# A change to a kernel

A Trainium2 kernel in raw Bass. Each change is traced through the code before it is run; then its result is given, and at the end why.

## The inputs

The reference program's inputs, by name, type and shape:

~~~text
x: float32 [8, 128, 512]
ctx_4096: float32 [8, 128, 512]
mask_BxSxS2_ff1: float32 [8, 128, 128]
L0_attn_Wq: float32 [512, 512]
L0_attn_bq: float32 [512]
L0_attn_Wk: float32 [512, 512]
L0_attn_bk: float32 [512]
L0_attn_Wv: float32 [512, 512]
L0_attn_bv: float32 [512]
L0_attn_Wo: float32 [512, 512]
L0_attn_bo: float32 [512]
L0_xattn_wq: float32 [512, 4096]
L0_xattn_wk: float32 [512, 1024]
L0_xattn_wv: float32 [512, 1024]
L0_xattn_wo: float32 [4096, 512]
L0_ffn_gate_qweight: int32 [64, 1376]
L0_ffn_gate_scales: float16 [4, 1376]
L0_ffn_gate_zeros: int32 [4, 172]
L0_ffn_up_qweight: int32 [64, 1376]
L0_ffn_up_scales: float16 [4, 1376]
L0_ffn_up_zeros: int32 [4, 172]
L0_ffn_down_qweight: int32 [172, 512]
L0_ffn_down_scales: float16 [11, 512]
L0_ffn_down_zeros: int32 [11, 64]
~~~

## The kernel

This version passes the check below. Parts that the changes do not touch are left out, as marked.

~~~python
from contextlib import ExitStack
import numpy as np
import concourse.bass as bass
from concourse import mybir
ALU = mybir.AluOpType
ACT = mybir.ActivationFunctionType
AX_X = mybir.AxisListType.X
F32 = mybir.dt.float32
F16 = mybir.dt.float16
BF16 = mybir.dt.bfloat16
I32 = mybir.dt.int32
U16 = mybir.dt.uint16
P = 128
NB, S, D = 8, 128, 512
# ... lines 15 to 18 left out
BH = HALF // S
# ... lines 20 to 23 left out
INTER, GS, PACK = 1376, 128, 8
NI = -(-INTER // P)
# ... lines 26 to 29 left out
E_W = 8
# ... lines 31 to 35 left out
E_I = 3
# ... lines 37 to 42 left out
ORDER = ([(0, 0), (1, 0), (0, 1), (1, 1)] + [(g, h) for g in range(2, G - 2) for h in range(NHALF)]
# ... lines 44 to 46 left out
STEPS = len(ORDER) * BH
# ... lines 48 to 67 left out
ROPES = [f for f, (_, kind, _) in enumerate(FILLS) if kind in "qk"]
BLOCK_OF = {(g, h): n for n, (g, h) in enumerate(ORDER)}
def fills_at(t):
    return [f for f, fill in enumerate(FILLS) if fill[0] == t]
def find_fill(kind, *what):
    return FILLS.index(next(f for f in FILLS if f[1] == kind and f[2] == what))
def ropes_before(f):
    return sum(1 for r in ROPES if r < f)
def first_fill(g):
    return min(f for f, (_, kind, what) in enumerate(FILLS) if kind in "kvq" and ORDER[what[0]][0] == g)
def last_fill(g):
    return max(f for f, (_, kind, what) in enumerate(FILLS) if kind in "kvq" and ORDER[what[0]][0] == g)
def last_merge(g):
    return BH * BLOCK_OF[(g, NHALF - 1)] + BH - 1
def masked_late(v):
    return sum(1 for f in fills_at(T0 + v) if FILLS[f][1] in "kvq") == 2
MASKED_LATE = [v for v in range(STEPS) if masked_late(v)]
# ... lines 85 to 100 left out
APPLY_SLOT = {(0, b): FILLS[find_fill("o", b)][0] + 1 for b in range(NB)}
APPLY_SLOT.update({(1, b): T0 + BH * (BLOCK_OF[(G - 1, b // BH)]) + b % BH + 5 for b in range(NB)})
LATE_TURN = {APPLY_SLOT[(1, b)] + 1: b for b in range(BH, NB)}
GATE_UP = ([(i, 0) for i in range(4)] + [(i, 1) for i in range(4)]
           + [(i, h) for i in range(4, NI) for h in range(NHALF)])
GU_POS = {ih: n for n, ih in enumerate(GATE_UP)}
EARLY_GU = {END - 2: [0], END: [1], END + 2: [2], END + 4: [3]}
CODES_SLOT = {0: T0 + 48, 1: T0 + 50, 2: T0 + 53, 3: T0 + 57, 4: T0 + 62}
WEIGHTS_SLOT = {0: T0 + 50, 1: T0 + 52, 2: T0 + 56, 3: T0 + 61}
# ... lines 110 to 115 stand in the diff
    with ExitStack() as ctx:
        def sem(name):
            return ctx.enter_context(nc.semaphore(name))
        def sb(name, shape, dt, stack=ctx):
            return stack.enter_context(nc.sbuf_tensor(name, shape, dt))
        bank = [ctx.enter_context(nc.psum_tensor(f"bank{i}", [P, 512], F32)) for i in range(8)]
        res = sb("res", [P, NB, D], F32)
        aTh = sb("aTh", [P, NK, T], F16)
        aTl = sb("aTl", [P, NK, T], F16)
        prob = sb("prob", [P, 2, 512], F32)
        pT = sb("pT", [P, 2, 2, 512], F16)
# ... lines 127 to 131 left out
        mbias = sb("mbias", [P, NB, S], BF16)
        bcol = sb("bcol", [P, 3, NK], F32)
        bcols = sb("bcols", [P, 3, NK], F32)
        cosq = sb("cosq", [P, S], F32)
        sinq = sb("sinq", [P, S], F32)
        cosk = sb("cosk", [P, S], F32)
        sink = sb("sink", [P, S], F32)
# ... lines 139 to 148 left out
        def at(kb, name, shape, dt):
            with ExitStack() as place:
                if kb:
                    sb(f"under_{name}", [P, int(kb * 512)], F16, place)
                return sb(name, shape, dt, place)
        qstk = at(0, "qstk", [P, 2, 4, HALF], F16)
        kstk = at(8, "kstk", [P, 2, 2, 4, HALF], F16)
        q1h, q1l = at(24, "q1h", [P, HALF], F16), at(25, "q1l", [P, HALF], F16)
        k1h, k1l = at(26, "k1h", [P, HALF], F16), at(27, "k1l", [P, HALF], F16)
        v1h = at(28, "v1h", [P, 2, BH, HC, HD1 + 1], F16)
        v1l = at(30.25, "v1l", [P, 2, BH, HC, HD1], F16)
        onrm = at(32.25, "onrm", [P, 2, P], F32)
        oTh, oTl = at(33.5, "oTh", [P, NK, T], F16), at(41.5, "oTl", [P, NK, T], F16)
        woTh, woTl = at(49.5, "woTh", [P, NK, D], F16), at(53.5, "woTl", [P, NK, D], F16)
        xs = [at(57.5, "xs0", [P, NK, HALF], F32), at(65.5, "xs1", [P, NK, HALF], F32)]
        w1s = [at(73.5, "w1s0", [P, 3, NK, P], F32), at(65.5, "w1s1", [P, 3, NK, P], F32)]
        w1h = [at(kb, f"w1h{c}", [P, 3, NK, P], F16) for c, kb in enumerate((79.5, 85.5, 155.5, 119.5))]
        w1l = [at(kb, f"w1l{c}", [P, 3, NK, P], F16) for c, kb in enumerate((82.5, 88.5, 158.5, 127.5))]
        qkf = at(91.5, "qkf", [P, 2, HALF], F32)
        woTs = at(95.5, "woTs", [P, NK, D], F32)
        mask_f = at(103.5, "mask_f", [P, NB, S], F32)
        bo_bc = at(107.5, "bo_bc", [P, D], F32)
        tri_f = at(109.5, "tri_f", [P, P], F32)
        tz, ts = at(110, "tz", [NR, D // PACK], I32), at(110.25, "ts", [NR, D], F16)
        znb = at(111.25, "znb", [NR, D], I32)
        z1, sw = at(113.25, "z1", [NR, D], F16), at(114.25, "sw", [NR, D], F16)
        cTh, cTl = at(139.5, "cTh", [P, NK, T], F16), at(147.5, "cTl", [P, NK, T], F16)
        xqs = at(57.5, "xqs", [P, NK, QH * DK], F32)
        xks, xvs = at(65.5, "xks", [P, NK, DK], F32), at(67.5, "xvs", [P, NK, DK], F32)
        xqh, xql = at(115.5, "xqh", [P, 2, NK, QH * DK], F16), at(123.5, "xql", [P, 2, NK, QH * DK], F16)
        xkh, xkl = at(131.5, "xkh", [P, 2, NK, DK], F16), at(133.5, "xkl", [P, 2, NK, DK], F16)
        xvh, xvl = at(135.5, "xvh", [P, 2, NK, DK], F16), at(137.5, "xvl", [P, 2, NK, DK], F16)
        rcos, rsin = at(79.5, "rcos", [P, 2, HALF], F32), at(83.5, "rsin", [P, 2, HALF], F32)
        rot = at(87.5, "rot", [P, 2, HALF], F32)
        q2h, q2l = at(0, "q2h", [P, 2, QH, HALF], F16), at(8, "q2l", [P, 2, QH, HALF], F16)
        k2h, k2l = at(91.5, "k2h", [P, 2, HALF], F16), at(93.5, "k2l", [P, 2, HALF], F16)
        v2h, v2l = at(95.5, "v2h", [P, 2, BH, DK], F16), at(97.5, "v2l", [P, 2, BH, DK], F16)
        xos = at(99.5, "xos", [P, QH, D], F32)
        xoh, xol = at(107.5, "xoh", [P, 2, QH, D], F16), at(69.5, "xol", [P, 2, QH, D], F16)
        pn = at(16, "pn", [P, 2, 2, 512], F16)
        o2h, o2l = at(20, "o2h", [P, 2, QH, S], F16), at(22, "o2l", [P, 2, QH, S], F16)
        qst = at(24, "qst", [P, 2, 3 * D], U16)
        tst = at(30, "tst", [P, 2, 2, 3 * D], F16)
        nib = at(42, "nib", [P, 3 * D], U16)
        dif = at(45, "dif", [P, 2, 3 * D], F16)
        deq = at(51, "deq", [P, 2, 3 * D], F32)
        wg_at = (63, 155.5, 99.5, 103.5)
# ... lines 196 to 203 stand in the diff
        sig, gated = at(79.5, "sig", [P, 2, HALF], F32), at(83.5, "gated", [P, 2, HALF], F32)
        yh = at(4, "yh", [P, 2, D], F16)
        early_in, table_in, res_in, wo1_in, codes_tab_in = (
            sem("early_in"), sem("table_in"), sem("res_in"), sem("wo1_in"), sem("codes_tab_in"))
        w1_in, ctx_in, x_in = sem("w1_in"), [sem("ctx_in0"), sem("ctx_in1")], [sem(f"x_in{k}") for k in range(NK)]
        x_late, w1_first, bias_in = sem("x_late"), [sem(f"w1_first{i}") for i in range(6)], sem("bias_in")
        first_hi, first_lo, idle_zero, idle_done = sem("first_hi"), sem("first_lo"), sem("idle_zero"), sem("idle_done")
        xT_hi, xT_lo, cT_hi, cT_lo = sem("xT_hi"), sem("xT_lo"), sem("cT_hi"), sem("cT_lo")
        consts_ready, mask_ready, res_ready, zeroed, power_set = (
            sem("consts_ready"), sem("mask_ready"), sem("res_ready"), sem("zeroed"), sem("power_set"))
        scaled_bias, wo1_hi, wo1_ready = sem("scaled_bias"), sem("wo1_hi"), sem("wo1_ready")
        w1_hi, w1_lo = sem("w1_hi"), sem("w1_lo")
        piece_scaled, piece_hi = sem("piece_scaled"), sem("piece_hi")
        k1_psum, q1_psum, v1_psum = sem("k1_psum"), sem("q1_psum"), sem("v1_psum")
        k1_f32, q1_f32, v1_hi, v1_lo = sem("k1_f32"), sem("q1_f32"), sem("v1_hi"), sem("v1_lo")
        qk_hi, qk_lo = sem("qk_hi"), sem("qk_lo")
        k1_out, q1_out, stack_in = sem("k1_out"), sem("q1_out"), [sem("stack_in0"), sem("stack_in1")]
        s_psum, nmax_done, ebias_done, exp_done = sem("s_psum"), sem("nmax_done"), sem("ebias_done"), sem("exp_done")
        t_psum, pT_hi, pT_lo = sem("t_psum"), sem("pT_hi"), sem("pT_lo")
        pv_done, rden_done, onrm_done, oT_psum = sem("pv_done"), sem("rden_done"), sem("onrm_done"), sem("oT_psum")
        oT_hi, oT_lo = sem("oT_hi"), sem("oT_lo")
        ln_sum, ln_stat, ln_aggr, ln_ve, ln_rs, ln_out = (
            sem("ln_sum"), sem("ln_stat"), sem("ln_aggr"), sem("ln_ve"), sem("ln_rs"), sem("ln_out"))
        xt_hi, late_psum, late_hi, late_lo = sem("xt_hi"), sem("late_psum"), sem("late_hi"), sem("late_lo")
        xq_in, xkv_in, xo_in = sem("xq_in"), sem("xkv_in"), sem("xo_in")
        xq_hi, xq_lo, xo_hi, xo_lo = sem("xq_hi"), sem("xq_lo"), sem("xo_hi"), sem("xo_lo")
        fill_psum, fill_free, rope_rot, rope_hi, rope_lo = (
            sem("fill_psum"), sem("fill_free"), sem("rope_rot"), sem("rope_hi"), sem("rope_lo"))
        v2_hi = sem("v2_hi")
        c_masked = sem("c_masked")
        c_s, c_nmax, c_ebias, c_exp = sem("c_s"), sem("c_nmax"), sem("c_ebias"), sem("c_exp")
        c_dens, c_rden, c_pnrm, c_pn_hi, c_pn_lo = sem("c_dens"), sem("c_rden"), sem("c_pnrm"), sem("c_pn_hi"), sem("c_pn_lo")
        c_pT_in = [sem("c_pT_in0"), sem("c_pT_in1")]
        c_pv, c_o_hi, c_o_lo, c_wo, c_acc = sem("c_pv"), sem("c_o_hi"), sem("c_o_lo"), sem("c_wo"), sem("c_acc")
        tab_step, tab_ready, tab_out, codes_in = sem("tab_step"), sem("tab_ready"), sem("tab_out"), [sem("codes_in0"), sem("codes_in1")]
        f_nib, f_dif, f_deq, f_whi, f_wlo, f_dlo = (
# ... lines 240 to 245 stand in the diff
            pe.matmul(out_ap, ah, bl, start=False, stop=False)
            return pe.matmul(out_ap, al, bh, start=False, stop=last)
        def rope_out(f):
            _, kind, what = FILLS[f]
            if kind == "k":
                return k2h[:, what[0] % 2, :], k2l[:, what[0] % 2, :]
            return q2h[:, what[0] % 2, what[1], :], q2l[:, what[0] % 2, what[1], :]
        def block_cols(n):
            half = ORDER[n][1]
            return slice(half * HALF, (half + 1) * HALF)
        def batch_of(v):
            return ORDER[v // BH][1] * BH + v % BH
        def proj_bank(j, which):
# ... lines 259 to 264 stand in the diff
        @block.sync
        def _(sp):
            def load_w1(c):
                sp.wait_ge(w1_lo, 3 if c == 2 else 3 * c)
                for i, w in enumerate((wkT, wqT, wvT)):
                    sp.dma_start(w1s[0][:, i, :, :], w.rearrange("(k p) n -> p k n", p=P)[:, :, c * P:(c + 1) * P]).then_inc(w1_in, 16)
            def keep_rows(j, first, done, counted):
# ... lines 272 to 274 left out
                for i, src in enumerate((k1h, k1l) if first == 0 else (q1h, q1l)):
                    sp.dma_start(stack_d[j % 2, first + i], src[:, :]).then_inc(done, 16)
            def keep_first_keys():
                sp.wait_ge(first_lo, 1)
                for i, src in enumerate((k1h, k1l)):
                    sp.dma_start(stack_d[0, i], src[:, :]).then_inc(k1_out, 16)
            def bring_keys(j):
# ... lines 282 to 284 left out
                for slot, part in enumerate((0, 1, 0)):
                    for side in range(2):
                        rows = slice(slot * ROWS + side * HD1, slot * ROWS + (side + 1) * HD1)
                        sp.dma_start(kstk[rows, j % 2, side, :, :],
                                     stack_d[j % 2, part].rearrange("(p s d) t -> s d p t", s=2, d=HD1)[side]
                                     ).then_inc(stack_in[j % 2], 16)
            def stack_rows(j):
# ... lines 292 to 297 left out
                for slot, part in enumerate((2, 2, 3)):
                    sp.dma_start(qstk[slot * ROWS:(slot + 1) * ROWS, j % 2, :, :],
                                 stack_d[j % 2, part].rearrange("(p r) t -> r p t", r=ROWS)).then_inc(stack_in[j % 2], 16)
# ... lines 301 to 311 left out
            def load_o(g):
                if g == 0:
                    sp.wait_ge(wo1_ready, NK)
                    sp.wait_ge(mask_ready, 1)
                    sp.wait_ge(res_ready, NB)
# ... lines 317 to 319 left out
            def turn_probabilities(v):
# ... lines 321 to 323 left out
                else:
                    sp.wait_ge(pv_done, STEPS1)
                sp.dma_start_transpose(pT[:, v % 2, :, :].rearrange("p c (h q) -> p (c h) q", q=S),
                                       pn[:, v % 2, :, :].rearrange("p c k -> p (c k)")).then_inc(c_pT_in[v % 2], 16)
            def load_codes(i):
                if i == 0:
# ... lines 330 to 339 stand in the diff
            def load_ctx(half):
                sp.dma_start(xs[half][:, :, :],
                             ctxT.rearrange("(k p) t -> p k t", p=P)[:, :, half * HALF:(half + 1) * HALF]).then_inc(ctx_in[half], 16)
            load_first_w1(0, 0, wkT)
            for k in range(NK):
                sp.dma_start(xs[0][:, k, :], xT[k * P:(k + 1) * P, 0:HALF]).then_inc(x_in[k], 16)
            load_first_w1(0, 1, wqT)
            load_first_w1(0, 2, wvT)
            for i, w in enumerate((wkT, wqT, wvT)):
# ... lines 349 to 365 left out
            sp.dma_start(bo_bc[:, :], bo.partition_broadcast(P)).then_inc(res_in, 16)
# ... lines 367 to 375 left out
            for t, src in enumerate((z1, sw)):
                sp.dma_start(tables_d[t], src[:, :]).then_inc(tab_out, 16)
# ... lines 378 to 403 left out
            for b in range(NB):
                sp.wait_ge(ln_out, 2 * NB + b + 1)
                sp.dma_start(out[b], res[:, b, :]).then_inc(out_done, 16)
            sp.wait_ge(out_done, 16 * NB)
        @block.gpsimd
        def _(pool):
# ... lines 410 to 415 left out
            def split_keys(j):
# ... lines 417 to 420 left out
                nc.gpsimd.tensor_tensor(k1l[:, :], qkf[:, 0, :], k1h[:, :], ALU.subtract).then_inc(qk_lo, 1)
            def split_queries(j):
# ... lines 423 to 426 left out
                nc.gpsimd.tensor_tensor(q1l[:, :], qkf[:, 1, :], q1h[:, :], ALU.subtract).then_inc(qk_lo, 1)
            def add_bias(b):
                if b == 0:
                    pool.wait_ge(res_in, 32)
                nc.gpsimd.tensor_tensor(res[:, b, :], res[:, b, :], bo_bc[:, :], ALU.add).then_inc(res_ready, 1)
            pieces_done = 0
            def split_piece(hi, lo, src, lo_done):
                nonlocal pieces_done
                pieces_done += 1
                nc.gpsimd.tensor_scalar(src, src, 2.0 ** E_W, None, ALU.mult).then_inc(piece_scaled, 1)
# ... lines 437 to 439 left out
                nc.gpsimd.tensor_tensor(lo, src, hi, ALU.subtract).then_inc(lo_done, 1)
# ... lines 441 to 466 left out
            def rotation_sum(f):
# ... lines 468 to 471 left out
                nc.gpsimd.tensor_tensor(rot[:, r % 2, :], rcos[:, r % 2, :], rsin[:, r % 2, :], ALU.add).then_inc(rope_rot, 1)
            def rotated_lo(f):
# ... lines 474 to 476 left out
                nc.gpsimd.tensor_tensor(lo, rot[:, r % 2, :], hi, ALU.subtract).then_inc(rope_lo, 1)
            def p_norm(v):
                pool.wait_ge(c_rden, v + 1)
                nc.gpsimd.tensor_tensor(prob[:, v % 2, :].rearrange("p (h k) -> p h k", h=QH),
                                        prob[:, v % 2, :].rearrange("p (h k) -> p h k", h=QH),
                                        rden2[:, v % 2, :].unsqueeze(2).to_broadcast([P, QH, S]),
                                        ALU.mult).then_inc(c_pnrm, 1)
            def p_lo(v):
                pool.wait_ge(c_pn_hi, v + 1)
                nc.gpsimd.tensor_tensor(pn[:, v % 2, 1, :], prob[:, v % 2, :], pn[:, v % 2, 0, :], ALU.subtract).then_inc(c_pn_lo, 1)
            def scale_codes(i):
# ... lines 488 to 495 stand in the diff
                    pool.wait_ge(ln_out, e - 2)
                nc.gpsimd.tensor_scalar(lnve[:, e % 3, :], lnmv[:, e % 3, 1:2], EPS, None, ALU.add).then_inc(ln_ve, 1)
                pool.wait_ge(ln_ve, e + 1)
                nc.gpsimd.tensor_tensor(lnrs[:, e % 3, :], lnve[:, e % 3, :], power[:, :], ALU.pow).then_inc(ln_rs, 1)
            def inverse_sds(layer, t):
                for (norm, b), slot in APPLY_SLOT.items():
                    if norm == layer and slot == t + 1:
                        inverse_sd(layer * NB + b)
            for t in range(FIRST, END + 7):
# ... lines 505 to 510 left out
                if BIAS_SLOT <= t < BIAS_SLOT + NB:
                    add_bias(t - BIAS_SLOT)
                if 1 <= v <= STEPS:
# ... lines 514 to 518 left out
                if 0 <= v < STEPS:
# ... lines 520 to 524 left out
                    if f in ROPES:
                        rotation_sum(f)
                for i in CODES_SLOT:
                    if CODES_SLOT[i] == t:
                        scale_codes(i)
                inverse_sds(0, t)
# ... lines 531 to 536 stand in the diff
            def split_hi(dst, src, e):
                return nc.scalar.activation(dst, src, ACT.Copy, scale=2.0 ** e)
            def w1_split_hi(c, i):
                if c < 2:
                    act.wait_ge(w1_first[3 * c + i], 16)
                elif i == 0:
                    act.wait_ge(w1_in, 48)
                split_hi(w1h[c][:, i, :, :], w1s[c % 2][:, i, :, :], E_W).then_inc(w1_hi, 1)
            def k1_out_f32(j):
# ... lines 546 to 551 left out
                column = dict(scale=2.0 ** (E_QK - E_X - E_W), bias=bcols[:, 1, j % NK:j % NK + 1])
# ... lines 553 to 555 left out
            def q1_out_f32(j):
# ... lines 557 to 561 left out
                column = dict(scale=2.0 ** (E_QK - E_X - E_W), bias=bcols[:, 0, j % NK:j % NK + 1])
# ... lines 563 to 565 left out
            def v1_out(j):
# ... lines 567 to 569 left out
                nc.scalar.activation(v1h[:, j % 2, :, :, 0:HD1],
                                     proj_bank(j, "v")[:, :].rearrange("p (b h d) -> p b h d", b=BH, h=HC),
                                     ACT.Copy, scale=2.0 ** (E_V1 - E_X - E_W)).then_inc(v1_hi, 1)
            def exps1(u):
# ... lines 574 to 580 left out
                for j in range(4):
                    last = nc.scalar.activation(prob[:, u % 2, j * S:(j + 1) * S],
                                                bank[2 + u % 2][:, j * S:(j + 1) * S], ACT.Exp,
# ... lines 584 to 592 left out
            def qkv_hi(g, piece):
# ... lines 594 to 603 left out
                split_hi(dst, src, E_W).then_inc(xq_hi, 1)
            def o_weight_hi(g, h):
                if h == 0:
                    act.wait_ge(xo_in, 16 * (g + 1))
                if g >= 2:
                    act.wait_ge(c_wo, last_merge(g - 2) + 1)
                split_hi(xoh[:, g % 2, h, :], xos[:, h, :], E_W).then_inc(xo_hi, 1)
# ... lines 611 to 617 left out
            def values_hi(f):
# ... lines 619 to 622 left out
                split_hi(v2h[:, n % 2, :, :], bank[f % 2][:, :].rearrange("p (b d) -> p b d", b=BH),
                         E_V2 - E_X - E_W).then_inc(v2_hi, 1)
            def turned_hi(f):
                b = FILLS[f][2][1]
                act.wait_ge(fill_psum, f + 1)
                split_hi(aTh[:, :, b * S:(b + 1) * S], by_k(bank[f % 2][:, :]), E_X).then_inc(xt_hi, 1)
            def late_turned_hi(b):
                act.wait_ge(late_psum, b - BH + 1)
                split_hi(aTh[:, :, b * S:(b + 1) * S], by_k(bank[4 + b % 2][:, :]), E_X).then_inc(late_hi, 1)
# ... lines 632 to 657 left out
            def bring_first_queries():
                act.wait_ge(q1_out, 32)
                for slot, part in enumerate((2, 2, 3)):
                    act.dma_start(qstk[slot * ROWS:(slot + 1) * ROWS, 0, :, :],
                                  stack_d[0, part].rearrange("(p r) t -> r p t", r=ROWS)).then_inc(stack_in[0], 16)
# ... lines 663 to 700 left out
            def exps(v):
# ... lines 702 to 707 left out
                for j in range(QH):
                    last = nc.scalar.activation(prob[:, v % 2, j * S:(j + 1) * S],
                                                bank[2 + v % 2][:, j * S:(j + 1) * S], ACT.Exp,
# ... lines 711 to 720 left out
            def o_hi(v):
                act.wait_ge(c_pv, v + 1)
                if v >= 2:
                    act.wait_ge(c_wo, v - 1)
                split_hi(o2h[:, v % 2, :, :], bank[4 + v % 2][:, :].rearrange("p (h t) -> p h t", h=QH), -E_P).then_inc(c_o_hi, 1)
            def weights_hi(i):
                act.wait_ge(f_deq, i + 1)
                if i == 2:
                    act.wait_ge(xo_lo, QH * G)
                if i == 3:
                    act.wait_ge(rope_lo, len(ROPES))
                if i >= 4:
# ... lines 733 to 739 stand in the diff
                    act.wait_ge(f_gated, n - 1)
                nc.scalar.activation(sig[:, n % 2, :], bank[2 * (n % 2)][:, :], ACT.Sigmoid,
                                     scale=2.0 ** (-E_X - E_W)).then_inc(f_sig, 1)
            def inter_hi(n):
                i, half = GATE_UP[n]
                act.wait_ge(f_inter, n + 1)
                nc.scalar.activation(inh[i][:, half * HALF:(half + 1) * HALF], gated[:, n % 2, :],
                                     ACT.Copy).then_inc(f_ihi, 1)
            for t in range(T0, END + 7):
                v = t - T0
                if 1 <= v <= STEPS:
                    p_hi(v - 1)
                rotations(fills_at(t - 1)[:1])
                if v < STEPS:
# ... lines 754 to 756 left out
                if 2 <= v <= STEPS + 1:
# ... lines 758 to 768 left out
            for n in range(len(GU_USE), len(GATE_UP)):
                if n % 2 == 0 and n // 2 + 1 < NI and n >= 6:
# ... lines 771 to 774 left out
        def _(dve):
            def split_lo(dst, src, hi, e):
                return nc.vector.scalar_tensor_tensor(out=dst, in0=src, scalar=2.0 ** e, in1=hi,
                                                      op0=ALU.mult, op1=ALU.subtract)
            def w1_split_lo(c, i):
                dve.wait_ge(w1_hi, 3 * c + i + 1)
                split_lo(w1l[c][:, i, :, :], w1s[c % 2][:, i, :, :], w1h[c][:, i, :, :], E_W).then_inc(w1_lo, 1)
            def ctx_split(half, k):
                cols, pieces = slice(half * HALF, (half + 1) * HALF), list(CTX_SLOT).index((half, k)) + 1
                dve.wait_ge(ctx_in[half], 16)
                nc.vector.tensor_scalar(cTh[:, k, cols], xs[half][:, k, :], 2.0 ** E_X, None, ALU.mult).then_inc(cT_hi, 1)
                dve.wait_ge(cT_hi, pieces)
                split_lo(cTl[:, k, cols], xs[half][:, k, :], cTh[:, k, cols], E_X).then_inc(cT_lo, 1)
            def wo1_split(k):
                dve.wait_ge(wo1_in, 16)
                nc.vector.tensor_scalar(woTh[:, k, :], woTs[:, k, :], 2.0 ** E_W, None, ALU.mult).then_inc(wo1_hi, 1)
                dve.wait_ge(wo1_hi, k + 1)
                split_lo(woTl[:, k, :], woTs[:, k, :], woTh[:, k, :], E_W).then_inc(wo1_ready, 1)
            def v1_split_lo(j):
                dve.wait_ge(v1_hi, j + 1)
                split_lo(v1l[:, j % 2, :, :, :].rearrange("p b h d -> p (b h) d"),
                         proj_bank(j, "v")[:, :].rearrange("p (b h d) -> p (b h) d", b=BH, h=HC),
                         v1h[:, j % 2, :, :, :].rearrange("p b h d -> p (b h) d")[:, :, 0:HD1],
                         E_V1 - E_X - E_W).then_inc(v1_lo, 1)
# ... lines 799 to 809 left out
            def normalise(w):
# ... lines 811 to 816 left out
                nc.vector.tensor_tensor(onrm[:, w % 2, :].rearrange("p (h d) -> p h d", h=HC), o[:, :, 0:HD1],
                                        rden1[:, w % 2, :].unsqueeze(2).to_broadcast([P, HC, HD1]),
                                        ALU.mult).then_inc(onrm_done, 1)
            def turned_out(j):
# ... lines 821 to 823 left out
                nc.vector.tensor_scalar(oTh[:, c, cols], bank[6][:, :], bias, None, ALU.add).then_inc(oT_hi, 1)
                dve.wait_ge(oT_hi, j + 1)
                nc.vector.scalar_tensor_tensor(out=oTl[:, c, cols], in0=bank[6][:, :], scalar=bias, in1=oTh[:, c, cols],
                                               op0=ALU.add, op1=ALU.subtract).then_inc(oT_lo, 1)
# ... lines 828 to 838 left out
            def normalised(layer, b):
                e, r = layer * NB + b, res[:, b, :]
                dve.wait_ge(ln_rs, e + 1)
                nc.vector.tensor_scalar(r, r, lnmv[:, e % 3, 0:1], lnrs[:, e % 3, :], ALU.subtract,
                                        ALU.mult).then_inc(ln_out, 1)
            def add_self(f):
# ... lines 845 to 847 left out
                nc.vector.scalar_tensor_tensor(out=res[:, b, :], in0=bank[f % 2][:, :], scalar=2.0 ** (-E_V1 - E_W),
                                               in1=res[:, b, :], op0=ALU.mult, op1=ALU.add).then_inc(fill_free, 1)
            def turned_lo(f):
                layer, b = FILLS[f][2]
                dve.wait_ge(xt_hi, sum(1 for k in FILLS[:f + 1] if k[1] == "t"))
                split_lo(aTl[:, :, b * S:(b + 1) * S], by_k(bank[f % 2][:, :]), aTh[:, :, b * S:(b + 1) * S],
                         E_X).then_inc(fill_free, 1)
            def late_turned_lo(b):
                dve.wait_ge(late_hi, b - BH + 1)
                split_lo(aTl[:, :, b * S:(b + 1) * S], by_k(bank[4 + b % 2][:, :]), aTh[:, :, b * S:(b + 1) * S],
                         E_X).then_inc(late_lo, 1)
# ... lines 859 to 874 left out
            def values_lo(f):
                n = FILLS[f][2][0]
                dve.wait_ge(v2_hi, n + 1)
                split_lo(v2l[:, n % 2, :, :], bank[f % 2][:, :].rearrange("p (b d) -> p b d", b=BH),
                         v2h[:, n % 2, :, :], E_V2 - E_X - E_W).then_inc(fill_free, 1)
# ... lines 880 to 890 left out
            def qkv_lo(g, piece):
# ... lines 892 to 895 left out
                split_lo(dst, src, hi, E_W).then_inc(xq_lo, 1)
            def o_weight_lo(g, h):
                dve.wait_ge(xo_hi, QH * (g - len(POOL_OUT)) + h + 1)
                split_lo(xol[:, g % 2, h, :], xos[:, h, :], xoh[:, g % 2, h, :], E_W).then_inc(xo_lo, 1)
# ... lines 900 to 912 left out
            def row_max(v):
# ... lines 914 to 916 left out
                if v in MASKED_LATE:
                    full = bank[2 + v % 2][:, :].rearrange("p (h k) -> p h k", h=QH)
                    if v == MASKED_LATE[0]:
                        dve.wait_ge(mask_ready, 1)
                    nc.vector.tensor_tensor(full, full, mbias[:, batch_of(v), :].unsqueeze(1).to_broadcast([P, QH, S]),
                                            ALU.add).then_inc(c_masked, 1)
                    dve.wait_ge(c_masked, MASKED_LATE.index(v) + 1)
                nc.vector.tensor_reduce(nmax[:, v % 2, :], bank[2 + v % 2][:, :].rearrange("p (h k) -> p h k", h=QH),
# ... lines 925 to 928 left out
            def o_lo(v):
                dve.wait_ge(c_o_hi, v + 1)
                if v >= 2:
                    dve.wait_ge(c_wo, v - 1)
                split_lo(o2l[:, v % 2, :, :], bank[4 + v % 2][:, :].rearrange("p (h t) -> p h t", h=QH), o2h[:, v % 2, :, :],
                         -E_P).then_inc(c_o_lo, 1)
            def add_out(v):
                r = res[:, batch_of(v), :]
                dve.wait_ge(c_wo, v + 1)
                if v < BH:
                    dve.wait_ge(ln_out, batch_of(v) + 1)
                nc.vector.scalar_tensor_tensor(out=r, in0=bank[6 + v % 2][:, :], scalar=2.0 ** (-E_V2 - E_W),
                                               in1=r, op0=ALU.mult, op1=ALU.add).then_inc(c_acc, 1)
            def table_shift():
                dve.wait_ge(codes_tab_in, 48)
                nc.vector.tensor_tensor(znb[:, :].rearrange("r (w j) -> r w j", j=PACK),
                                        tz[:, :].unsqueeze(2).to_broadcast([NR, D // PACK, PACK]),
                                        shz[0:NR, :].unsqueeze(1).to_broadcast([NR, D // PACK, PACK]),
                                        ALU.logical_shift_right).then_inc(tab_step, 1)
            def table_scales():
                nc.vector.tensor_scalar(sw[:, :], ts[:, :], 2.0 ** E_W, None, ALU.mult).then_inc(tab_ready, 1)
# ... lines 950 to 952 left out
            def table_zeros():
                dve.wait_ge(tab_step, 2)
                nc.vector.tensor_scalar(z1[:, :], znb[:, :], 1.0, None, ALU.add).then_inc(tab_ready, 1)
            def codes(i):
                dve.wait_ge(codes_in[i % 2], 32 * (i // 2 + 1))
                nc.vector.tensor_scalar(nib[:, :], qst[:, i % 2, :], shq[:, 0:1], 15, ALU.logical_shift_right,
                                        ALU.bitwise_and).then_inc(f_nib, 1)
# ... lines 960 to 972 stand in the diff
                    dve.wait_ge(f_ilo, n - 1)
                nc.vector.tensor_tensor(gated[:, n % 2, :], bank[2 * (n % 2)][:, :], sig[:, n % 2, :],
                                        ALU.mult).then_inc(f_gated, 1)
                dve.wait_ge(f_gated, n + 1)
                dve.wait_ge(f_up, n + 1)
                nc.vector.scalar_tensor_tensor(out=gated[:, n % 2, :], in0=bank[2 * (n % 2) + 1][:, :],
                                               scalar=2.0 ** (E_I - 2 * E_X - 2 * E_W), in1=gated[:, n % 2, :],
                                               op0=ALU.mult, op1=ALU.mult).then_inc(f_inter, 1)
            def inter_lo(n):
                i, half = GATE_UP[n]
                cols = slice(half * HALF, (half + 1) * HALF)
                dve.wait_ge(f_ihi, n + 1)
                nc.vector.tensor_tensor(inl[i][:, cols], gated[:, n % 2, :], inh[i][:, cols],
                                        ALU.subtract).then_inc(f_ilo, 1)
# ... lines 987 to 989 left out
            def x_split_lo(half, k):
                cols = slice(half * HALF, (half + 1) * HALF)
                dve.wait_ge(xT_hi, half * NK + k + 1)
                split_lo(aTl[:, k, cols], xs[0][:, k, :], aTh[:, k, cols], E_X).then_inc(xT_lo, 1)
            def first_split_lo(i):
# ... lines 995 to 997 left out
                nc.vector.tensor_tensor(dst[:, :], qkf[:, i, :], hi[:, :], ALU.subtract).then_inc(first_lo, 1)
# ... lines 999 to 1003 left out
            for t in range(FIRST, T0):
# ... lines 1005 to 1034 left out
                for step, work in enumerate((table_shift, table_digits, table_zeros, table_scales)):
                    if t == TABLE_SLOT + step:
                        work()
                if t == MASK_SLOT:
                    dve.wait_ge(table_in, 96)
                    nc.vector.tensor_scalar(mbias[:, :, :], mask_f[:, :, :], 0.0, NEG, ALU.is_equal,
                                            ALU.mult).then_inc(mask_ready, 1)
# ... lines 1042 to 1044 left out
            for t in range(T0, END + 7):
                v = t - T0
                if 4 <= v < STEPS + 4:
# ... lines 1048 to 1050 left out
                if v < STEPS:
# ... lines 1052 to 1057 left out
                if v < STEPS:
# ... lines 1059 to 1062 left out
                if 2 <= v <= STEPS + 1:
# ... lines 1064 to 1075 left out
                        gate_times_up(n)
                        inter_lo(n)
            for n in range(len(GU_USE), len(GATE_UP)):
                if n % 2 == 0 and n // 2 + 1 < NI and n >= 6:
                    weights_lo(n // 2 + 1)
                gate_times_up(n)
# ... lines 1082 to 1096 stand in the diff
            pe_ = nc.tensor
            def project(dst, wh, wl, xh, xl, cols):
                for k in range(NK):
                    last = split_products(pe_, dst, wh[k], wl[k], xh[:, k, cols], xl[:, k, cols], k == 0, k == NK - 1)
                return last
            def project_rows(dst, xh, xl, wh, wl, t0):
                for k in range(NK):
                    last = split_products(pe_, dst, xh[:, k, t0:t0 + S], xl[:, k, t0:t0 + S], wh[k], wl[k],
                                          k == 0, k == NK - 1)
                return last
            def project_part(dst, wh, wl, cols, part, first=False):
                for k in (2 * part, 2 * part + 1):
                    if first:
                        pe.wait_ge(xT_lo, k + 1)
                    last = split_products(pe_, dst, wh[:, k, :], wl[:, k, :], aTh[:, k, cols], aTl[:, k, cols],
                                          k == 0, k == NK - 1)
                return last
            def keys1(j, part):
                c, cols = j % NK, slice(j // NK * HALF, (j // NK + 1) * HALF)
                if part == 0:
# ... lines 1117 to 1121 left out
                last = project_part(proj_bank(j, "k")[:, :], w1h[c][:, 0, :, :], w1l[c][:, 0, :, :], cols, part,
                                    first=(j == 0))
                if part == 1:
                    last.then_inc(k1_psum, 1)
            def queries1(j, part):
                c, cols = j % NK, slice(j // NK * HALF, (j // NK + 1) * HALF)
                if part == 0:
                    pe.wait_ge(w1_lo, 3 * c + 2)
                if part == 0 and j >= 1:
                    pe.wait_ge(v1_lo, j)
                last = project_part(proj_bank(j, "q")[:, :], w1h[c][:, 1, :, :], w1l[c][:, 1, :, :], cols, part)
                if part == 1:
                    last.then_inc(q1_psum, 1)
            def values1(j, b):
# ... lines 1136 to 1139 left out
                last = project_rows(proj_bank(j, "v")[:, b * P:(b + 1) * P], aTh, aTl, [w1h[c][:, 2, k, :] for k in range(NK)],
                                    [w1l[c][:, 2, k, :] for k in range(NK)], half * HALF + b * S)
                if b == BH - 1:
                    last.then_inc(v1_psum, 1)
            def scores1(u):
                j, n = u // TILES1, u % TILES1
                t = slice(n // 2 * S, (n // 2 + 1) * S)
# ... lines 1147 to 1152 left out
                dst = bank[2 + u % 2][:, :].rearrange("p (h k) -> p h k", h=4)
                pe_.matmul(dst, identb[:, :], tri[:, :].unsqueeze(1).to_broadcast([P, 4, S]), start=True, stop=False)
# ... lines 1155 to 1182 left out
            def turn_out1(w):
# ... lines 1184 to 1187 left out
                pe_.transpose(bank[6][:, b * S:(b + 1) * S], onrm[:, w % 2, :], ident[:, :]).then_inc(oT_psum, 1)
            def fill(f):
# ... lines 1190 to 1224 left out
                else:
                    layer, b = what
                    pe.wait_ge(ln_out, layer * NB + b + 1)
# ... lines 1228 to 1230 left out
            def late_turn(b):
                pe.wait_ge(ln_out, NB + b + 1)
                if b >= BH + 2:
                    pe.wait_ge(late_lo, b - BH - 1)
                elif b == BH:
                    pe.wait_ge(c_o_lo, STEPS - 1)
                else:
                    pe.wait_ge(c_o_lo, STEPS)
# ... lines 1239 to 1241 left out
            def scores(v):
                n = v // BH
                b, t = batch_of(v), slice(v % BH * S, (v % BH + 1) * S)
# ... lines 1245 to 1252 left out
                full = bank[2 + v % 2]
                late = v in MASKED_LATE
                if not late:
                    pe_.matmul(full[:, :].rearrange("p (h k) -> p h k", h=QH), identb[:, :],
                               mbias[:, b, :].unsqueeze(1).to_broadcast([P, QH, S]), start=True, stop=False)
                for h in range(QH):
                    dst = full[:, h * S:(h + 1) * S]
                    pe_.matmul(dst, q2h[:, n % 2, h, t], k2h[:, n % 2, t], start=late, stop=False)
                    pe_.matmul(dst, q2h[:, n % 2, h, t], k2l[:, n % 2, t], start=False, stop=False)
                    last = pe_.matmul(dst, q2l[:, n % 2, h, t], k2h[:, n % 2, t], start=False,
                                      stop=(late or h == QH - 1))
                last.then_inc(c_s, 1)
            def weigh(v):
# ... lines 1266 to 1275 left out
                split_products(pe_, bank[4 + v % 2][:, :], v2h[:, n % 2, v % BH, :], v2l[:, n % 2, v % BH, :], pT[:, v % 2, 0, :],
                               pT[:, v % 2, 1, :], True, True).then_inc(c_pv, 1)
            def merge(v):
# ... lines 1279 to 1286 left out
                for h in range(QH):
                    last = split_products(pe_, bank[6 + v % 2][:, :], o2h[:, v % 2, h, :], o2l[:, v % 2, h, :],
                                          xoh[:, g % 2, h, :], xol[:, g % 2, h, :], h == 0, h == QH - 1)
                last.then_inc(c_wo, 1)
            def gate_up(n):
                i, half = GATE_UP[n]
                cols = slice(half * HALF, (half + 1) * HALF)
# ... lines 1294 to 1296 left out
                if n == 1:
                    pe.wait_ge(c_exp, STEPS)
                if n >= 2:
                    pe.wait_ge(f_inter, n - 1)
                if n == GU_POS[(0, 1)]:
                    pe.wait_ge(late_lo, BH)
# ... lines 1303 to 1318 stand in the diff
                last = pe_.matmul(bank[7][:, :], pT[:, 0, 0, 0:P], pT[:, 0, 0, :], start=True, stop=True)
            last.then_inc(idle_done, 1)
            for t in range(FIRST, T0):
                j, n = t // TILES1, t % TILES1
                if 0 <= t < STEPS1:
                    scores1(t)
# ... lines 1325 to 1340 left out
            for t in range(T0, END + 7):
                v = t - T0
                if v < STEPS:
# ... lines 1344 to 1346 left out
                if 2 <= v <= STEPS + 1:
# ... lines 1348 to 1350 left out
                if 3 <= v <= STEPS + 2:
                    merge(v - 3)
                if t in LATE_TURN:
                    late_turn(LATE_TURN[t])
                for n in EARLY_GU.get(t, ()):
                    gate_up(n)
# ... lines 1357 to 1362 stand in the diff
    inv = (1.0 / np.float32(10000.0) ** (ar(0, DK, 2, dtype=np.float32) / np.float32(DK))).astype(np.float32)
    ang = (ar(S, dtype=np.float32)[None, :] * inv[:, None]).astype(np.float32)
    cos, sin = np.cos(ang).astype(np.float32), np.sin(ang).astype(np.float32)
    cos = np.concatenate([cos, cos], 0)
    sin = np.concatenate([sin, -sin], 0)
    root = np.float32(1.0 / np.sqrt(DK))
    part = ar(P)
    return {
        "ident": np.eye(P, dtype=np.float32),
        "tri": np.where(part[None, :] > part[:, None], np.float32(NEG), np.float32(0)).astype(np.float32),
        "cosq": cos * root, "sinq": sin * root, "cosk": cos, "sink": sin,
        "shq": (4 * (part % 4)).astype(np.uint16)[:, None],
        "shz": np.tile((4 * ar(PACK)).astype(np.int32)[None, :], (P, 1)),
    }
def layout(inputs):
    a = {k: np.asarray(v) for k, v in inputs.items()}
    r = {
        "x": a["x"], "xT": a["x"].reshape(T, D).T, "ctxT": a["ctx_4096"].reshape(T, D).T,
# ... lines 1381 to 1390 left out
    def k_tiles(v, n):
        return wide(v, NI * n).reshape(NK, -1, NI, n).transpose(2, 1, 0, 3).reshape(NI, -1, NK * n)
# ... lines 1393 to 1399 left out
    fq.append(q.reshape(NI, P, D))
# ... lines 1401 to 1403 left out
    r["fs"], r["fz"] = np.stack(fs, 1).reshape(NR, D), np.stack(fz, 1).reshape(NR, D // PACK)
# ... lines 1405 to 1407 left out
_SCRATCH = {"stack": (2, 4, P, HALF), "tables": (2, NR, D)}
def kernel(**inputs):
# ... lines 1410 to 1414 left out
    for name in _ARGS:
        if name in _SCRATCH:
            args.append(nc.dram_tensor(name, _SCRATCH[name], F16).ap())
# ... lines 1418 to 1421 left out
    out = nc.dram_tensor("out", (NB, S, D), F32, kind="ExternalOutput").ap()
    decoder_kernel(nc, *args, out)
    return run_bass_kernel_spmd(nc, [arrays], core_ids=[0]).results[0]["out"]
~~~

## The check

Each version is built for the chip and then run in the instruction-level simulator with its race detector on. The run must end, and the outputs must be finite and agree with the reference within bounds. A version can fail by a data race, a semaphore race, a deadlock, NaN or inf, wrong values, a read of memory that it has not written, or a refusal by the build. The simulator fills memory that was never written with NaN and refuses most reads of bytes that still belong to an earlier tile.

## Change 1, to the kernel above

~~~diff
--- before.py
+++ after.py
@@ -110,6 +110,8 @@
 LOAD_CODES = {0: T0 + 4, 1: T0 + 6}
 LOAD_CODES.update({i + 2: slot + 1 for i, slot in CODES_SLOT.items() if slot < T0 + 60})
 GU_USE = {0: END - 1, 1: END + 1, 2: END + 4, 3: END + 5}
+DOWN_CODES = (7, 8, 9, 10)
+DOWN_SPLIT = tuple(i for i in range(NI) if i not in DOWN_CODES)
 LAST_TILE = {b: max(v for v in range(STEPS) if ORDER[v // BH][1] * BH + v % BH == b) for b in range(NB)}
 def decoder_kernel(nc, x, xT, ctxT, mask, wqT, wkT, wvT, woT, bq, bk, bv, bo, xwq, xwk, xwv, xwo,
                    fq, fs, fz, stack_d, tables_d, ident_d, tri_d, cosq_d, sinq_d, cosk_d, sink_d, shq_d, shz_d, out):
@@ -196,8 +198,11 @@
         wgh = [at(kb, f"wgh{i}", [P, 2, D], F16) for i, kb in enumerate(wg_at)]
         wgl = [at(kb + 2, f"wgl{i}", [P, 2, D], F16) for i, kb in enumerate(wg_at)]
         wd_at = (67, 77.5, 159.5, 87.5, 89.5, 91.5, 93.5, 95.5, 97.5, 107.5, 109.5)
-        wdh = [at(kb, f"wdh{i}", [P, D], F16) for i, kb in enumerate(wd_at)]
-        wdl = [at(kb + 1, f"wdl{i}", [P, D], F16) for i, kb in enumerate(wd_at)]
+        wdh = {i: at(wd_at[i], f"wdh{i}", [P, D], F16) for i in DOWN_SPLIT}
+        wdl = {i: at(wd_at[i] + 1, f"wdl{i}", [P, D], F16) for i in DOWN_SPLIT}
+        wdc = {i: at(wd_at[i], f"wdc{i}", [P, D], F16) for i in DOWN_CODES}
+        wds = {i: at(wd_at[i] + 1, f"wds{i}", [P, D], F16) for i in DOWN_CODES}
+        part = at(42, "part", [P, len(DOWN_CODES), D], F32)
         in_at = (115.5, 119.5, 123.5, 127.5, 131.5, 135.5, 139.5, 143.5, 147.5, 151.5, 0)
         inh = [at(kb, f"inh{i}", [P, T], F16) for i, kb in enumerate(in_at)]
         inl = [at(kb + 2, f"inl{i}", [P, T], F16) for i, kb in enumerate(in_at)]
@@ -240,6 +245,8 @@
             sem("f_nib"), sem("f_dif"), sem("f_deq"), sem("f_whi"), sem("f_wlo"), sem("f_dlo"))
         f_gate, f_up, f_sig, f_gated, f_inter, f_ihi, f_ilo = (
             sem("f_gate"), sem("f_up"), sem("f_sig"), sem("f_gated"), sem("f_inter"), sem("f_ihi"), sem("f_ilo"))
+        f_dcode, scales_in, f_yc, f_part, f_pair, f_parts = (
+            sem("f_dcode"), sem("scales_in"), sem("f_yc"), sem("f_part"), sem("f_pair"), sem("f_parts"))
         f_y, f_y16, out_done = sem("f_y"), sem("f_y16"), sem("out_done")
         def split_products(pe, out_ap, ah, al, bh, bl, first, last):
             pe.matmul(out_ap, ah, bh, start=first, stop=False)
@@ -259,6 +266,10 @@
             return bank[(3 * j + "kqv".index(which)) % 2]
         def turn_bank(u):
             return bank[4 + 3 * (u % 2)]
+        def part_bank(use):
+            return bank[(use + 4) % 6]
+        def split_before(i):
+            return sum(1 for k in DOWN_SPLIT if k < i)
         def by_k(tile):
             return tile.rearrange("p (k t) -> p k t", k=NK)
         block = ctx.enter_context(nc.Block())
@@ -330,10 +341,15 @@
                     sp.wait_ge(fill_free, find_fill("o", NB - 1) + 1)
                 if i >= 2:
                     sp.wait_ge(f_deq, i - 1)
+                if i - 2 in DOWN_CODES:
+                    sp.wait_ge(f_dcode, DOWN_CODES.index(i - 2) + 1)
                 sp.dma_start(qst[:, i % 2, :].rearrange("p (m n) -> p m n", m=3),
                              fq[i].rearrange("m p n -> p m n")).then_inc(codes_in[i % 2], 16)
                 sp.dma_start(tst[:, i % 2, :, :],
                              tables_d[:, 3 * i:3 * i + 3, :].rearrange("t m n -> t (m n)").partition_broadcast(P)).then_inc(codes_in[i % 2], 16)
+                if i in DOWN_CODES:
+                    sp.wait_ge(c_wo, STEPS)
+                    sp.dma_start(wds[i][:, :], tables_d[1, 3 * i + 2, :].partition_broadcast(P)).then_inc(scales_in, 16)
             def load_first_w1(c, i, w):
                 sp.dma_start(w1s[c][:, i, :, :],
                              w.rearrange("(k p) n -> p k n", p=P)[:, :, c * P:(c + 1) * P]).then_inc(w1_first[3 * c + i], 16)
@@ -488,8 +504,17 @@
                 pool.wait_ge(f_dif, i + 1)
                 if i >= 2:
                     pool.wait_ge(f_wlo, i - 1)
-                    pool.wait_ge(f_dlo, i - 1)
-                nc.gpsimd.tensor_tensor(deq[:, i % 2, :], dif[:, i % 2, :], tst[:, i % 2, 1, :], ALU.mult).then_inc(f_deq, 1)
+                    pool.wait_ge(f_dlo, split_before(i - 1))
+                w = (2 if i in DOWN_CODES else 3) * D
+                nc.gpsimd.tensor_tensor(deq[:, i % 2, 0:w], dif[:, i % 2, 0:w], tst[:, i % 2, 1, 0:w], ALU.mult).then_inc(f_deq, 1)
+            def add_parts(b):
+                pairs = len(DOWN_CODES) // 2
+                for p in range(pairs):
+                    pool.wait_ge(f_part, len(DOWN_CODES) * b + 2 * p + 2)
+                    nc.gpsimd.tensor_tensor(part[:, 2 * p, :], part[:, 2 * p, :], part[:, 2 * p + 1, :],
+                                            ALU.add).then_inc(f_pair, 1)
+                pool.wait_ge(f_pair, pairs * (b + 1))
+                nc.gpsimd.tensor_tensor(part[:, 0, :], part[:, 0, :], part[:, 2, :], ALU.add).then_inc(f_parts, 1)
             def inverse_sd(e):
                 pool.wait_ge(ln_aggr, e + 1)
                 if e >= 3:
@@ -531,6 +556,7 @@
             for i in range(len(CODES_SLOT), NI):
                 scale_codes(i)
             for b in range(NB):
+                add_parts(b)
                 inverse_sd(2 * NB + b)
         @block.scalar
         def _(act):
@@ -733,7 +759,8 @@
                     act.wait_ge(f_up, GU_POS[(i - 4, 1)] + 1)
                 nc.scalar.activation(wgh[i % 4][:, :, :].rearrange("p m n -> p (m n)"), deq[:, i % 2, 0:2 * D],
                                      ACT.Copy).then_inc(f_whi, 1)
-                nc.scalar.activation(wdh[i][:, :], deq[:, i % 2, 2 * D:], ACT.Copy).then_inc(f_whi, 1)
+                if i in DOWN_SPLIT:
+                    nc.scalar.activation(wdh[i][:, :], deq[:, i % 2, 2 * D:], ACT.Copy).then_inc(f_whi, 1)
             def gate_sigmoid(n):
                 act.wait_ge(f_gate, n + 1)
                 if n >= 2:
@@ -960,13 +987,17 @@
                 dve.wait_ge(f_nib, i + 1)
                 if i >= 2:
                     dve.wait_ge(f_deq, i - 1)
-                nc.vector.tensor_tensor(dif[:, i % 2, :], nib[:, :], tst[:, i % 2, 0, :], ALU.subtract).then_inc(f_dif, 1)
+                w = (2 if i in DOWN_CODES else 3) * D
+                nc.vector.tensor_tensor(dif[:, i % 2, 0:w], nib[:, 0:w], tst[:, i % 2, 0, 0:w], ALU.subtract).then_inc(f_dif, 1)
+                if i in DOWN_CODES:
+                    nc.vector.tensor_tensor(wdc[i][:, :], nib[:, 2 * D:], tst[:, i % 2, 0, 2 * D:], ALU.subtract).then_inc(f_dcode, 1)
             def weights_lo(i):
-                dve.wait_ge(f_whi, 2 * i + 1)
+                dve.wait_ge(f_whi, i + split_before(i) + 1)
                 nc.vector.tensor_tensor(wgl[i % 4][:, :, :].rearrange("p m n -> p (m n)"), deq[:, i % 2, 0:2 * D],
                                         wgh[i % 4][:, :, :].rearrange("p m n -> p (m n)"), ALU.subtract).then_inc(f_wlo, 1)
-                dve.wait_ge(f_whi, 2 * i + 2)
-                nc.vector.tensor_tensor(wdl[i][:, :], deq[:, i % 2, 2 * D:], wdh[i][:, :], ALU.subtract).then_inc(f_dlo, 1)
+                if i in DOWN_SPLIT:
+                    dve.wait_ge(f_whi, i + split_before(i) + 2)
+                    nc.vector.tensor_tensor(wdl[i][:, :], deq[:, i % 2, 2 * D:], wdh[i][:, :], ALU.subtract).then_inc(f_dlo, 1)
             def gate_times_up(n):
                 dve.wait_ge(f_sig, n + 1)
                 if n >= 2:
@@ -1082,15 +1113,28 @@
                 if n % 2 == 1 and 5 <= (n + 5) // 2 < NI:
                     codes((n + 5) // 2)
                 inter_lo(n)
+            def scale_part(b, e):
+                use = len(DOWN_CODES) * b + e
+                dve.wait_ge(f_yc, use + 1)
+                if use == 0:
+                    dve.wait_ge(scales_in, 16 * len(DOWN_CODES))
+                nc.vector.scalar_tensor_tensor(out=part[:, e, :], in0=part_bank(use)[:, :], scalar=2.0 ** (-E_I - E_W),
+                                               in1=wds[DOWN_CODES[e]][:, :], op0=ALU.mult, op1=ALU.mult).then_inc(f_part, 1)
             def add_ffn(b):
                 dve.wait_ge(f_y, b + 1)
-                nc.vector.tensor_scalar(yh[:, b % 2, :], bank[4 + b % 4][:, :], 2.0 ** (-E_I - E_W), None,
-                                        ALU.mult).then_inc(f_y16, 1)
+                dve.wait_ge(f_parts, b + 1)
+                nc.vector.scalar_tensor_tensor(out=yh[:, b % 2, :], in0=bank[6 + b % 2][:, :], scalar=2.0 ** (-E_I - E_W),
+                                               in1=part[:, 0, :], op0=ALU.mult, op1=ALU.add).then_inc(f_y16, 1)
                 dve.wait_ge(f_y16, b + 1)
                 nc.vector.tensor_tensor(res[:, b, :], res[:, b, :], yh[:, b % 2, :], ALU.add).then_inc(ln_sum, 1)
+            for e in range(len(DOWN_CODES)):
+                scale_part(0, e)
             for b in range(NB):
                 add_ffn(b)
                 statistics(2, b)
+                if b + 1 < NB:
+                    for e in range(len(DOWN_CODES)):
+                        scale_part(b + 1, e)
                 normalised(2, b)
         @block.tensor
         def _(pe):
@@ -1303,16 +1347,29 @@
                 for m, done in ((0, f_gate), (1, f_up)):
                     project(bank[2 * (n % 2) + m][:, :], [wgh[i % 4][:, m, k * P:(k + 1) * P] for k in range(NK)],
                             [wgl[i % 4][:, m, k * P:(k + 1) * P] for k in range(NK)], aTh, aTl, cols).then_inc(done, 1)
+            def down_codes(b):
+                if b % BH == 0:
+                    pe.wait_ge(f_ilo, GU_POS[(NI - 1, b // BH)] + 1)
+                if b == 0:
+                    pe.wait_ge(f_dcode, len(DOWN_CODES))
+                    pe.wait_ge(late_lo, BH)
+                for e, k in enumerate(DOWN_CODES):
+                    use = len(DOWN_CODES) * b + e
+                    if use in (2, 4):
+                        pe.wait_ge(f_inter, len(GATE_UP) - 2 + use // 2)
+                    if use >= 6:
+                        pe.wait_ge(f_part, use - 5)
+                    dst, ti = part_bank(use)[:, :], slice(b * S, (b + 1) * S)
+                    pe_.matmul(dst, inh[k][:, ti], wdc[k][:, :], start=True, stop=False)
+                    pe_.matmul(dst, inl[k][:, ti], wdc[k][:, :], start=False, stop=True).then_inc(f_yc, 1)
             def down(b):
-                pe.wait_ge(f_ilo, GU_POS[(NI - 1, b // BH)] + 1)
                 if b == 0:
-                    pe.wait_ge(f_dlo, NI)
-                    pe.wait_ge(late_lo, BH)
-                if b >= 4:
-                    pe.wait_ge(f_y16, b - 3)
-                for k in range(NI):
-                    last = split_products(pe_, bank[4 + b % 4][:, :], inh[k][:, b * S:(b + 1) * S], inl[k][:, b * S:(b + 1) * S],
-                                          wdh[k][:, :], wdl[k][:, :], k == 0, k == NI - 1)
+                    pe.wait_ge(f_dlo, len(DOWN_SPLIT))
+                if b >= 2:
+                    pe.wait_ge(f_y16, b - 1)
+                for k in DOWN_SPLIT:
+                    last = split_products(pe_, bank[6 + b % 2][:, :], inh[k][:, b * S:(b + 1) * S], inl[k][:, b * S:(b + 1) * S],
+                                          wdh[k][:, :], wdl[k][:, :], k == DOWN_SPLIT[0], k == DOWN_SPLIT[-1])
                 last.then_inc(f_y, 1)
             pe.wait_ge(idle_zero, 1)
             for i in range(IDLE):
@@ -1357,6 +1414,7 @@
             for n in range(len(GU_USE), len(GATE_UP)):
                 gate_up(n)
             for b in range(NB):
+                down_codes(b)
                 down(b)
 def constants():
     ar = np.arange
~~~

### Trace

1. Hunks in order.
   - `DOWN_CODES = (7, 8, 9, 10)` and `DOWN_SPLIT` = 0..6 are new.
   - `wdh`/`wdl` become dicts over 0..6. `wdc`/`wds` take the places of tiles 7..10, and `part` is 8 KiB at 42.
   - Six semaphores, `part_bank` and `split_before` are added.
   - `load_codes` gains an `f_dcode` wait and `wds` DMAs on `scales_in`.
   - Pool: a new `f_dlo` target, a narrower `deq`, and `add_parts`.
   - ACT: `wdh` is written only for 0..6.
   - DVE: narrower `dif`, a `wdc` write, new `f_whi` targets, `scale_part`, and an `add_ffn` with `part`.
   - PE: `down_codes` on banks 0..5, `down` on banks 6 and 7.

2. Addresses. `part` covers 42 to 50. `nib` is 42–45, `dif` slot 0 is 45–48, slot 1 is 48–51; `tst` ends at 42 and `deq` starts at 51. Can `part` be written while a code buffer is still read? The last `nib` reader is the `wdc[10]` subtraction on the DVE. PE waits `f_dcode` 4 before its first `f_yc`, and `scale_part(0, 0)` waits `f_yc` 1. `dif` is read by Pool's `deq` product: `f_deq` 11 releases ACT's `weights_hi(10)`, whose `f_whi` releases `weights_lo(10)` on the DVE, ahead of `scale_part`. Both ends are covered.

3. `wdc`/`wds` places: tile 7 at 95.5/96.5 (in `v2h`), 8 at 97.5/98.5 (in `v2l`), 9 at 107.5/108.5 and 10 at 109.5/110.5 (in `xoh`). The DVE now writes `wdc[7]` in `codes(7)`, which the printed loop calls at n = 9. Are merges still reading `xoh`? `gate_times_up(9)` waits `f_up` 10. Those matmuls follow every `merge` on PE, and the Trainium skill's TensorE page says matmuls start and complete in program order. For `wds`, `sp.wait_ge(c_wo, STEPS)` stands before the DMA. Merges need the weighed values, so `v2h`/`v2l` readers are finished too.

4. Does the new SP wait block work that the merges need? `load_codes(7)` already waits `f_deq` 6. `scale_codes(5)` is in Pool's tail loop (`range(len(CODES_SLOT), NI)`), after all `p_lo`. Its input `codes(5)` comes in the DVE tail at n = 5. A probability transpose queued behind `load_codes(7)` would already have hung, so `c_wo` does not need SP after that point. `scales_in` reaches 4 × 16 = 64, and the only wait is for 64, the full total.

5. Slot reuse of `tst`. `codes(7)` reads zeros for the third matrix after `f_dif`, so `f_deq` 8 no longer protects that read. `load_codes(9)` waits `f_dcode` 1 and `load_codes(10)` waits 2, naming tiles 7 and 8. `qst` is read only for `nib`, which precedes both. The `wdc` subtraction follows `f_nib`, with u16 and fp16 SBUF inputs and fp16 output, as `dif` has.

6. `f_whi` counts. Tiles 0..6 give two each, 14 in all; tiles 7..10 give one. `weights_lo(0)` waits 1 and 2; `weights_lo(6)` waits 6+6+1 = 13 and 14; `weights_lo(7)` waits 15; `weights_lo(10)` waits 18, the final count. `f_dlo` on Pool: i = 2 waits 1, i = 8 waits `split_before(7)` = 7, i = 9 and 10 wait 7. The `deq` third left unwritten for tiles 7..10 has no reader, since `weights_hi` and `weights_lo` read `0:2 * D`. The total of 7 matches PE's `len(DOWN_SPLIT)`.

7. Banks, `(use+4) % 6`: uses 0..5 take 4, 5, 0, 1, 2, 3; use 6 takes 4 again. Banks 4 and 5 last held late turns, and `late_lo` 4 closes them. GATE_UP has 22 entries; n = 20 uses banks 0 and 1, n = 21 uses 2 and 3. Use 2 waits `f_inter` 22−2+1 = 21, after the readers of n = 20; use 4 waits 22. Use 6 waits `f_part` 1, use 11 waits 6 (use 5 scaled), use 31 waits 26 (use 25, same bank). `f_yc` is on the second matmul of each pair, and each pair opens with `start=True` alone in its bank.

8. Banks 6 and 7: could `down(0)` overwrite a merge result before `add_out` reads it? The tail `weights_lo(6)` runs on the DVE at n = 10, after its slot loop, and gives `f_dlo` 7. The `f_ilo` 21 wait in `down_codes(0)` is later still. The DVE queue is strict FIFO, and `res` additions precede. For b = 2, `f_y16` 1 covers bank 6; for b = 7, `f_y16` 6 covers b = 5 on bank 7.

9. Reads by PE: `down_codes(0)` waits `f_ilo` 21, covering half 0 of all tiles; b = 4 waits 22. `down(b)` follows on the same queue and inherits both. `inl` needs `inh`, so both are written. `wdc` is covered by `f_dcode` 4.

10. `part` over trips. b = 0: DVE gives `f_part` 1..4. Pool adds 0+1 after 2 and 2+3 after 4, then waits `f_pair` 2 and adds 0+2, giving `f_parts` 1. `add_ffn(0)` waits that and reads `part[:, 0, :]`. `scale_part(1, 0)` comes after `f_y16` 1 was waited, so the read is done, and Pool's reads are done through `f_parts` 1. b = 7: `f_part` 32, `f_pair` 16, `f_parts` 8. Pool's pair additions touch disjoint slices.

11. Is there a circular wait? DVE does statistics(b), four scalings of b+1, then `normalised(b)`, which needs Pool's `inverse_sd(16+b)`. Pool reaches that after `add_parts(b)`, already done. The scalings of b+1 need `down_codes(b+1)`. Its uses 4b+4..4b+7 need `f_part` up to 4b+2, all from batch b. `down(b+1)` needs `f_y16` b, from batch b−1. PE never needs `normalised(b)`, so progress is steady.

12. Values. `wds[i]` loads `tables_d[1, 3*i+2]`, the row that sits at `tst[:, slot, 1, 2D:]`, constant over partitions and varying by output column. A tile's product therefore factors as scale × (inter × code). The scaled row carries 2^8 and `inh`/`inl` carry 2^3; the scalar 2^(−E_I−E_W) removes both. Codes minus zeros are small integers, exact in fp16. The padded rows of tile 10 enter by the same factors.

13. Legality. Both new `scalar_tensor_tensor` calls have one PSUM input and an SBUF output. `add_parts` on Pool touches only SBUF. Is the name `part` shadowed? The printed uses are parameters or locals of inner functions; block-level code in left-out lines cannot be checked. About 133 semaphores remain below the 256 on the core, of which some are reserved.

14. No fault survives in the printed lines. The riskiest new access is the overwrite of `nib` and `dif` by `part`, closed by `dve.wait_ge(f_yc, use + 1)` behind PE's `f_dcode` wait and by the `f_whi` chain. The next is the `wds` DMA over `v2h` and `xoh`, closed by `sp.wait_ge(c_wo, STEPS)`. The forecast is that the version passes.

Verdict before the run: it passes the check (chance of passing: 87 in 100).

### Result

The version passed the check. It also gave the right result on a Trainium2 chip.

## Why change 1 passed

A near version failed with a data race:

~~~text
PsumBankConflict: PSUM bank conflict (core 0): Activation READ(bank2) and the earlier PE WRITE(bank2) both use PSUM bank 2, partitions 0-31, and nothing orders them: the earlier instruction is PE instruction #6027 and engine Activation is only synchronized with PE instructions through #6009.
Prior Instruction I-13732 :  PE Matmult out=[dt.float32@bank2_set:[[512, 128], [1, 512]]] in=[dt.float16@wdc9_set:[[512, 128], [1, 512]], dt.float16@inl9_set:[[1024, 128], [1, 128]]] start_tensor_calc=False stop_tensor_calc=True tile_size=(128, 128) tile_position=(0, 0)  update:S[f_yc]++1
[cut]
~~~

From that version to this one:

~~~diff
--- before.py
+++ after.py
@@ -267,4 +267,6 @@
         def turn_bank(u):
             return bank[4 + 3 * (u % 2)]
+        def part_bank(use):
+            return bank[(use + 4) % 6]
         def split_before(i):
             return sum(1 for k in DOWN_SPLIT if k < i)
@@ -1117,5 +1119,5 @@
                 if use == 0:
                     dve.wait_ge(scales_in, 16 * len(DOWN_CODES))
-                nc.vector.scalar_tensor_tensor(out=part[:, e, :], in0=bank[use % 6][:, :], scalar=2.0 ** (-E_I - E_W),
+                nc.vector.scalar_tensor_tensor(out=part[:, e, :], in0=part_bank(use)[:, :], scalar=2.0 ** (-E_I - E_W),
                                                in1=wds[DOWN_CODES[e]][:, :], op0=ALU.mult, op1=ALU.mult).then_inc(f_part, 1)
             def add_ffn(b):
@@ -1354,7 +1356,9 @@
                 for e, k in enumerate(DOWN_CODES):
                     use = len(DOWN_CODES) * b + e
+                    if use in (2, 4):
+                        pe.wait_ge(f_inter, len(GATE_UP) - 2 + use // 2)
                     if use >= 6:
                         pe.wait_ge(f_part, use - 5)
-                    dst, ti = bank[use % 6][:, :], slice(b * S, (b + 1) * S)
+                    dst, ti = part_bank(use)[:, :], slice(b * S, (b + 1) * S)
                     pe_.matmul(dst, inh[k][:, ti], wdc[k][:, :], start=True, stop=False)
                     pe_.matmul(dst, inl[k][:, ti], wdc[k][:, :], start=False, stop=True).then_inc(f_yc, 1)
~~~

The tightest place is PE's reuse of banks 0 to 3 while the last gate/up results are still being read. `GATE_UP` has 22 entries. `down_codes(0)` waits `f_ilo` 21, which covers n = 20 (banks 0 and 1) and says nothing of n = 21, whose gate is in bank 2 and up in bank 3.

The near version used `bank[use % 6]`, so use 2, tile 9, wrote bank 2 with no further wait. The message names exactly that: a PE Matmult with `wdc9` and `inl9` writing bank 2 against an Activation read of bank 2. The reader is likely `gate_sigmoid(21)`; the message does not print that instruction.

Here `bank[(use + 4) % 6]` puts uses 0 and 1 in banks 4 and 5, free after `late_lo` 4. The line `pe.wait_ge(f_inter, len(GATE_UP) - 2 + use // 2)` gives 21 before bank 0 and 22 before bank 2. `f_inter` 22 follows `dve.wait_ge(f_sig, n + 1)` and both products of n = 21, so the ACT and DVE reads of banks 2 and 3 are over. From use 6 on, `f_part` guards reuse. The semaphore values come from the code. That an unordered pair of two engines on one bank and quadrant is a fault is stated by the message and by the Trainium skill's PSUM page.

The trace in hindsight. The forecast was right. Step 7 decided it: uses 0..5 in banks 4, 5, 0, 1, 2, 3, with `f_inter` 21 and 22 ahead of uses 2 and 4. Those values recount. One clause of step 11 does not recount: uses 4b+4 and 4b+5 wait `f_part` 4b−1 and 4b (from b = 1 on), which come from batch b−1, not b; its conclusion stands. Step 14 ranks the `part` overwrite and the `wds` DMA as riskiest, while the near version broke at the bank reuse that step 7 closes; step 7 leaves the ACT read implicit in `f_inter`. Step 4 leans on the SP order of the slot loop, which is left out, and step 13 leaves the shadowing of `part` open there; the passing run settles both for the simulator, and the chip gave the right result.

To carry over. When a change rotates new PE outputs through PSUM banks that an earlier phase used, list each bank's last ACT and DVE readers and check that the wait before the first new write counts the last trip, not the one before it.
